# FFN block quantisation: per-block scales moved from GpSimd to the Vector engine, block maxima placed in spare columns of the up-projection PSUM banks

A Trainium2 kernel in raw Bass, reviewed for correctness before it was run.

## The reference

~~~python
import numpy as np
import jax
import jax.numpy as jnp
def _softmax(x, axis=-1):
    return jax.nn.softmax(x, axis=axis)
def _gelu(x):
    return jax.nn.gelu(x, approximate=True)
def _silu(x):
    return jax.nn.silu(x)
def _sigmoid(x):
    return jax.nn.sigmoid(x)
def _layernorm(x, axis=-1, eps=1e-05):
    m = jnp.mean(x, axis=axis, keepdims=True)
    v = jnp.var(x, axis=axis, keepdims=True)
    return (x - m) / jnp.sqrt(v + eps)
def _scatter_add(tgt, idx, src, axis=0):
    return tgt.at[idx].add(src)
def _segment_sum(src, seg, n):
    return jax.ops.segment_sum(src, seg, n)
kernel_name = 'mk_hybrid_d1_jaxref_r8_807b40'
def setup_inputs(seed: int=0):
    np.random.seed(seed)
    _w = jnp.asarray
    def _L0_attn_a_setup():
        import jax, jax.numpy as jnp
        import numpy as np
        H = 16
        DH = 64
        M = 32
        ITERS = 6
        K = 13
        def moore_penrose_inverse(a, iters=ITERS):
            a_abs = jnp.abs(a)
            col = a_abs.sum(axis=-1)
            row = a_abs.sum(axis=-2)
            z = jnp.swapaxes(a, -1, -2) / (jnp.max(col) * jnp.max(row))
            I = jnp.eye(a.shape[-1], dtype=a.dtype)
            for _ in range(iters):
                az = a @ z
                z = 0.25 * z @ (13 * I - az @ (15 * I - az @ (7 * I - az)))
            return z
        key = jax.random.key(seed)
        k1, k2, k3, k4 = jax.random.split(key, 4)
        b, n, dim = (4, 512, 128)
        inner = H * DH
        x = jax.random.normal(k1, (b, n, dim), dtype=jnp.float32)
        w_qkv = jax.random.normal(k2, (dim, 3 * inner), dtype=jnp.float32) * 0.02
        w_conv = jax.random.normal(k3, (H, 1, K, 1), dtype=jnp.float32) * 0.1
        w_fc = jax.random.normal(k4, (inner, dim), dtype=jnp.float32) * 0.02
        b_fc = jnp.zeros((dim,), dtype=jnp.float32)
        return {'x': x, 'w_qkv': w_qkv, 'w_conv': w_conv, 'w_fc': w_fc, 'b_fc': b_fc}
    _L0_attn_a_in = _L0_attn_a_setup()
    def _L0_attn_b_setup():
        import jax, jax.numpy as jnp
        import numpy as np
        from jax import lax
        N_EMBD = 128
        N_HEAD = 16
        HEAD_DIM = N_EMBD // N_HEAD
        EPS = 1e-06
        B, T = (4, 256)
        def _feature_map(x):
            return jax.nn.elu(x) + 1.0
        key = jax.random.key(seed)
        ks = jax.random.split(key, 5)
        scale = 1.0 / np.sqrt(N_EMBD)
        return {'x': jax.random.normal(ks[0], (B, T, N_EMBD), jnp.float32), 'W_attn': jax.random.normal(ks[1], (N_EMBD, 3 * N_EMBD), jnp.float32) * scale, 'b_attn': jax.random.normal(ks[2], (3 * N_EMBD,), jnp.float32) * 0.01, 'W_proj': jax.random.normal(ks[3], (N_EMBD, N_EMBD), jnp.float32) * scale, 'b_proj': jax.random.normal(ks[4], (N_EMBD,), jnp.float32) * 0.01}
    _L0_attn_b_in = _L0_attn_b_setup()
    def _L0_ffn_setup():
        import jax, jax.numpy as jnp
        import numpy as np
        BLOCK = 16
        _GRID = jnp.array([0.0, 0.5, 1.0, 1.5, 2.0, 3.0, 4.0, 6.0], dtype=jnp.float32)
        _MID = jnp.array([0.25, 0.75, 1.25, 1.75, 2.5, 3.5, 5.0], dtype=jnp.float32)
        def fp4_quant_dequant(x):
            shape = x.shape
            xb = x.reshape(shape[:-1] + (shape[-1] // BLOCK, BLOCK))
            scale = jnp.max(jnp.abs(xb), axis=-1, keepdims=True) / 6.0
            scale = jnp.maximum(scale, jnp.float32(1e-12))
            xn = xb / scale
            idx = jnp.searchsorted(_MID, jnp.abs(xn))
            q = _GRID[idx] * jnp.sign(xn) * scale
            return q.reshape(shape)
        def fp4_linear(x, w):
            xq = fp4_quant_dequant(x)
            wq = fp4_quant_dequant(w)
            return jnp.einsum('bsk,nk->bsn', xq, wq)
        key = jax.random.key(seed)
        k1, k2, k3, k4 = jax.random.split(key, 4)
        H, I = (128, 352)
        x = jax.random.normal(k1, (4, 512, H), dtype=jnp.float32)
        w_gate = jax.random.normal(k2, (I, H), dtype=jnp.float32) * 0.02
        w_up = jax.random.normal(k3, (I, H), dtype=jnp.float32) * 0.02
        w_down = jax.random.normal(k4, (H, I), dtype=jnp.float32) * 0.02
        return {'x': x, 'w_gate': w_gate, 'w_up': w_up, 'w_down': w_down}
    _L0_ffn_in = _L0_ffn_setup()
    _d = {'L0_attn_a_x': _L0_attn_a_in['x'], 'L0_attn_a_w_qkv': _L0_attn_a_in['w_qkv'], 'L0_attn_a_w_conv': _L0_attn_a_in['w_conv'], 'L0_attn_a_w_fc': _L0_attn_a_in['w_fc'], 'L0_attn_a_b_fc': _L0_attn_a_in['b_fc'], 'L0_attn_b_W_attn': _L0_attn_b_in['W_attn'], 'L0_attn_b_b_attn': _L0_attn_b_in['b_attn'], 'L0_attn_b_W_proj': _L0_attn_b_in['W_proj'], 'L0_attn_b_b_proj': _L0_attn_b_in['b_proj'], 'L0_ffn_w_gate': _L0_ffn_in['w_gate'], 'L0_ffn_w_up': _L0_ffn_in['w_up'], 'L0_ffn_w_down': _L0_ffn_in['w_down']}
    _x0 = _d['L0_attn_a_x']
    _d['L0_attn_a_x'] = jax.random.normal(jax.random.fold_in(jax.random.key(seed), 1), (2, 2048, 128), dtype=_x0.dtype)
    del _x0
    return _d
def reference(L0_attn_a_x, L0_attn_a_w_qkv, L0_attn_a_w_conv, L0_attn_a_w_fc, L0_attn_a_b_fc, L0_attn_b_W_attn, L0_attn_b_b_attn, L0_attn_b_W_proj, L0_attn_b_b_proj, L0_ffn_w_gate, L0_ffn_w_up, L0_ffn_w_down):
    def _L0_attn_a_ref(x, w_qkv, w_conv, w_fc, b_fc):
        import jax, jax.numpy as jnp
        import numpy as np
        H = 16
        DH = 64
        M = 32
        ITERS = 6
        K = 13
        def moore_penrose_inverse(a, iters=ITERS):
            a_abs = jnp.abs(a)
            col = a_abs.sum(axis=-1)
            row = a_abs.sum(axis=-2)
            z = jnp.swapaxes(a, -1, -2) / (jnp.max(col) * jnp.max(row))
            I = jnp.eye(a.shape[-1], dtype=a.dtype)
            for _ in range(iters):
                az = a @ z
                z = 0.25 * z @ (13 * I - az @ (15 * I - az @ (7 * I - az)))
            return z
        b, n, dim = x.shape
        scale = DH ** (-0.5)
        qkv = x @ w_qkv
        q, k, v = jnp.split(qkv, 3, axis=-1)
        split_heads = lambda t: t.reshape(b, n, H, DH).transpose(0, 2, 1, 3)
        q, k, v = (split_heads(q) * scale, split_heads(k), split_heads(v))
        l = n // M
        q_l = q.reshape(b, H, M, l, DH).sum(axis=3) / l
        k_l = k.reshape(b, H, M, l, DH).sum(axis=3) / l
        sim1 = jnp.einsum('bhid,bhjd->bhij', q, k_l)
        sim2 = jnp.einsum('bhid,bhjd->bhij', q_l, k_l)
        sim3 = jnp.einsum('bhid,bhjd->bhij', q_l, k)
        attn1 = jax.nn.softmax(sim1, axis=-1)
        attn2 = jax.nn.softmax(sim2, axis=-1)
        attn3 = jax.nn.softmax(sim3, axis=-1)
        attn2_inv = moore_penrose_inverse(attn2)
        out = attn1 @ attn2_inv @ (attn3 @ v)
        res = jax.lax.conv_general_dilated(out, w_conv, window_strides=(1, 1), padding=((K // 2, K // 2), (0, 0)), feature_group_count=H, dimension_numbers=('NCHW', 'OIHW', 'NCHW'))
        out = out + res
        out = out.transpose(0, 2, 1, 3).reshape(b, n, H * DH)
        out = out @ w_fc + b_fc
        return out
    def _L0_attn_b_ref(x, W_attn, b_attn, W_proj, b_proj):
        import jax, jax.numpy as jnp
        import numpy as np
        from jax import lax
        N_EMBD = 128
        N_HEAD = 16
        HEAD_DIM = N_EMBD // N_HEAD
        EPS = 1e-06
        B, T = (4, 256)
        def _feature_map(x):
            return jax.nn.elu(x) + 1.0
        Bb, Tt, C = x.shape
        qkv = x @ W_attn + b_attn
        q, k, v = jnp.split(qkv, 3, axis=-1)
        def to_heads(t):
            return t.reshape(Bb, Tt, N_HEAD, HEAD_DIM).transpose(1, 0, 2, 3)
        q = _feature_map(to_heads(q))
        k = _feature_map(to_heads(k))
        v = to_heads(v)
        def step(carry, inp):
            kv, ksum = carry
            qt, kt, vt = inp
            kv = kv + kt[..., :, None] * vt[..., None, :]
            ksum = ksum + kt
            num = jnp.einsum('bhi,bhij->bhj', qt, kv)
            den = jnp.einsum('bhi,bhi->bh', qt, ksum)[..., None] + EPS
            return ((kv, ksum), num / den)
        init = (jnp.zeros((Bb, N_HEAD, HEAD_DIM, HEAD_DIM), x.dtype), jnp.zeros((Bb, N_HEAD, HEAD_DIM), x.dtype))
        _, y = lax.scan(step, init, (q, k, v))
        y = y.transpose(1, 0, 2, 3).reshape(Bb, Tt, C)
        return y @ W_proj + b_proj
    def _L0_ffn_ref(x, w_gate, w_up, w_down):
        import jax, jax.numpy as jnp
        import numpy as np
        BLOCK = 16
        _GRID = jnp.array([0.0, 0.5, 1.0, 1.5, 2.0, 3.0, 4.0, 6.0], dtype=jnp.float32)
        _MID = jnp.array([0.25, 0.75, 1.25, 1.75, 2.5, 3.5, 5.0], dtype=jnp.float32)
        def fp4_quant_dequant(x):
            shape = x.shape
            xb = x.reshape(shape[:-1] + (shape[-1] // BLOCK, BLOCK))
            scale = jnp.max(jnp.abs(xb), axis=-1, keepdims=True) / 6.0
            scale = jnp.maximum(scale, jnp.float32(1e-12))
            xn = xb / scale
            idx = jnp.searchsorted(_MID, jnp.abs(xn))
            q = _GRID[idx] * jnp.sign(xn) * scale
            return q.reshape(shape)
        def fp4_linear(x, w):
            xq = fp4_quant_dequant(x)
            wq = fp4_quant_dequant(w)
            return jnp.einsum('bsk,nk->bsn', xq, wq)
        gate = fp4_linear(x, w_gate)
        y = fp4_linear(x, w_up)
        h = jax.nn.silu(gate) * y
        return fp4_linear(h, w_down)
    x = L0_attn_a_x
    x = x + _L0_attn_a_ref(_layernorm(x, axis=-1), L0_attn_a_w_qkv, L0_attn_a_w_conv, L0_attn_a_w_fc, L0_attn_a_b_fc)
    x = x + _L0_ffn_ref(_layernorm(x, axis=-1), L0_ffn_w_gate, L0_ffn_w_up, L0_ffn_w_down)
    x = x + _L0_attn_b_ref(_layernorm(x, axis=-1), L0_attn_b_W_attn, L0_attn_b_b_attn, L0_attn_b_W_proj, L0_attn_b_b_proj)
    x = x + _L0_ffn_ref(_layernorm(x, axis=-1), L0_ffn_w_gate, L0_ffn_w_up, L0_ffn_w_down)
    return x
_drawn_inputs = setup_inputs
def setup_inputs(seed=0):
    import zlib
    import numpy as np
    out = dict(_drawn_inputs(seed))
    spreads = {'L0_attn_a_b_fc': (0.0, 0.1)}
    factors = {'L0_attn_a_w_qkv': 8.0,
     'L0_attn_a_w_conv': 8.0,
     'L0_attn_a_w_fc': 8.0,
     'L0_attn_b_b_attn': 5.357,
     'L0_attn_b_b_proj': 5.565,
     'L0_ffn_w_gate': 2.859,
     'L0_ffn_w_up': 2.781,
     'L0_ffn_w_down': 2.786}
    for name, (base, spread) in spreads.items():
        noise = np.random.default_rng([zlib.crc32(name.encode()), seed]).standard_normal(out[name].shape)
        drawn = base * np.exp(spread * noise) if base else spread * noise
        out[name] = jnp.asarray(drawn.astype(out[name].dtype))
    for name, factor in factors.items():
        out[name] = (out[name] * factor).astype(out[name].dtype)
    return out
~~~

## The kernel before

This version passed the check below.

Parts that the change does not touch are left out, as marked.

~~~python
from contextlib import ExitStack
import concourse.bass as bass
from concourse import mybir
F32 = mybir.dt.float32
BF16 = mybir.dt.bfloat16
ALU = mybir.AluOpType
ACT = mybir.ActivationFunctionType
AX = mybir.AxisListType.X
P = 128
B, N = 2, 2048
NT = N // P
TILES = B * NT
H, DH, M = 16, 64, 32
SEG = N // M
HM = H * M
KW = 13
HALO = KW // 2
WO = 114
WI = WO + 2 * HALO
NW = 3
GRP = NW * WO
NG = -(-N // GRP)
NPAD = NG * GRP + 2 * HALO
HG = 4
U = HG * B
CH = H * DH // P
ITERS = 6
F = 352
FK = (P, P, F - 2 * P)
BLK = 16
PN = TILES // 2
QN = TILES // 4
FILL = 4
HB, D = 16, 8
QD = 4
QW = QD * P
RG = 4
HR = HB // RG
VW = D + HR * D
RND = 4194304.0
RND_MIN = RND * (1.0 + 2.0 ** -7)
GATE_BANK, X_BANK, T_BANK, OUT_BANK = 0, 7, 5, 5
FRONT_A, FRONT_B, SCORE_BANK, STATE_BANK, NUM_BANK = 7, 0, 1, 5, 6
ATT_FILL = {13: -4, 19: -3, 25: -2, 31: -1}
LIN_FILL = {27: -4, 28: -3, 29: -2, 31: -1}
TIE = 1.0 - 2.0 ** -23
SQ = (RND / 6.0) ** 0.5
def build(nc, x_d, wqkv_d, wqkvT_d, band_d, wfc_d, bfc_d, wattn_d, battn_d, wproj_d, bproj_d,
          wg_d, wu_d, wd_d, eye_d, scaled_eye_d, tri_d, blockmask_d, headones_d, rowhead_d, valid_d, centre_d, out_d):
    with ExitStack() as ctx:
        def sb(name, shape, dt=F32):
            return ctx.enter_context(nc.sbuf_tensor(name, shape, dt))
        class Signals(dict):
            def __missing__(self, name):
                self[name] = ctx.enter_context(nc.semaphore(name))
# ... lines 56 to 60 left out
        X = sb("X", [P, TILES, P])
# ... lines 62 to 72 left out
        AT = arena[:, :].rearrange("p (g n) -> p g n", g=HG)
        XN = part(TILES * P).rearrange("p (t c) -> p t c", c=P)
# ... lines 75 to 79 left out
        XNT = xnt[:, :].rearrange("p (b n) -> p b n", b=B)
# ... lines 81 to 122 left out
        NWT = 6 * P + F
# ... lines 124 to 127 left out
        offset = sb("offset", [P, NWT], BF16)
        blk = sb("blk", [P, 3, NWT // BLK])
        xoff = sb("xoff", [P, QD * P], BF16)
        hoff = [sb("hoff0", [P, 2 * F], BF16), sb("hoff1", [P, 2 * F], BF16)]
        xblk = sb("xblk", [P, 3, QD * P // BLK])
        hblk = [sb("hblk0", [P, 3, 2 * F // BLK]), sb("hblk1", [P, 3, 2 * F // BLK])]
        wattn = sb("wattn", [P, 3 * P])
        bias_v = sb("bias_v", [P, P])
# ... lines 136 to 140 left out
        headones = sb("headones", [P, HB])
        rowhead = sb("rowhead", [P, HR])
        one = sb("one", [P, 1])
        used[0] = 0
        xb = part(QW).rearrange("p (k c) -> p k c", c=P)
        xbT, eq, ek, qk = (part(QW) for _ in range(4))
        phq, phk, kcum, qn = ([part(QW) for _ in range(2)] for _ in range(4))
        pk = [part(QW).rearrange("p (k c) -> p k c", c=P) for _ in range(2)]
        masked = [part(HB * P).rearrange("p (h t) -> p h t", t=P) for _ in range(2)]
        raw = part(2 * QW)
        den, rden = (part(QD * HB).rearrange("p (k h) -> p k h", h=HB) for _ in range(2))
        rdenB = part(QW)
        state, ynT = ([part(P) for _ in range(2)] for _ in range(2))
        qbd = [t[:, :].rearrange("p (h t) -> p h t", t=QW) for t in (wqkv, sb("qbd1", [P, HR * QW]))]
        vbd = [t[:, 0:QD * HB * VW].rearrange("p (k n) -> p k n", k=QD) for t in (early0, early1)]
        ps = ctx.enter_context(nc.psum_tensor("ps", [P, 8, 512], F32))
        psf = ps[:, :, :].rearrange("p a b -> p (a b)")
        def banks(k, n, width):
            return psf[:, k * 512:(k + n) * 512].rearrange("p (u n) -> p u n", n=width)
        def ffn_tiles(p, n):
            return p * TILES + n
        def ffn_pairs(p, n):
            return p * PN + n
        def ffn_quads(p, n):
            return p * QN + n
        def x_bank(q):
            return T_BANK if q > 0 else GATE_BANK
        def up_banks(r):
            return ps[:, 1 + 2 * (r % 2):3 + 2 * (r % 2), 0:F]
        def lin_states(n):
            return n - n // NT if n > 0 else 0
        block = ctx.enter_context(nc.Block())
        @block.sync
        def _(sp):
            xv = x_d.rearrange("b (t p) c -> p (b t) c", p=P)
            for q in range(TILES // QD):
                sp.dma_start(X[:, q * QD:(q + 1) * QD, :], xv[:, q * QD:(q + 1) * QD, :]).then_inc(s[f"x_loaded{q}"], 16)
            sp.wait_ge(s["wn_zeroed"], 1)
            for j, w in enumerate((wg_d, wu_d)):
                sp.dma_start(wn[:, 3 * j * P:(3 * j + 2) * P].rearrange("p (c n) -> p c n", n=P),
                             w[0:2 * P, :].rearrange("(c p) n -> p c n", p=P)).then_inc(s["ffn_loaded"], 16)
                sp.dma_start(wn[0:FK[2], (3 * j + 2) * P:(3 * j + 3) * P], w[2 * P:F, :]).then_inc(s["ffn_loaded"], 16)
            sp.dma_start(wn[:, 6 * P:NWT], wd_d).then_inc(s["ffn_loaded"], 16)
            for t, d in ((eye, eye_d), (kI, scaled_eye_d), (valid, valid_d), (tri, tri_d), (blockmask, blockmask_d),
                         (headones, headones_d), (rowhead, rowhead_d),
                         (centre, centre_d)):
                sp.dma_start(t[tuple(slice(None) for _ in t.shape)], d).then_inc(s["consts_loaded"], 16)
            sp.dma_start(wqkv[:, :], wqkv_d[:, 0:2 * H * DH]).then_inc(s["a_loaded"], 16)
            sp.dma_start(wqkvT, wqkvT_d.rearrange("(c p) n -> p c n", p=P)).then_inc(s["a_loaded"], 16)
            sp.dma_start(wfc[:, :, :], wfc_d.rearrange("(c p) n -> p c n", p=P)).then_inc(s["a_loaded"], 16)
            sp.dma_start(bfc[:, :], bfc_d.rearrange("(a n) -> a n", a=1).to_broadcast([P, P])).then_inc(s["a_loaded"], 16)
            sp.dma_start(band[:, :, :], band_d).then_inc(s["a_loaded"], 16)
            sp.dma_start(wattn[:, :], wattn_d).then_inc(s["b_loaded"], 16)
            for k in range(2):
                sp.dma_start(bias_qk[:, k:k + 1], battn_d[k * P:(k + 1) * P].rearrange("(p a) -> p a", a=1)).then_inc(s["b_loaded"], 16)
            sp.dma_start(bias_v[:, :], battn_d[2 * P:3 * P].rearrange("(a n) -> a n", a=1).to_broadcast([P, P])).then_inc(s["b_loaded"], 16)
            sp.dma_start(wproj[:, :], wproj_d).then_inc(s["b_loaded"], 16)
            sp.dma_start(bproj[:, :], bproj_d.rearrange("(a n) -> a n", a=1).to_broadcast([P, P])).then_inc(s["b_loaded"], 16)
            ov = out_d.rearrange("b (t p) c -> p (b t) c", p=P)
            for k in range(QN):
                sp.wait_ge(s["f_x_done"], ffn_pairs(1, 2 * k + 2))
                sp.dma_start(ov[:, QD * k:QD * (k + 1), :], X[:, QD * k:QD * (k + 1), :]).then_inc(s["stored"], 16)
            sp.wait_ge(s["stored"], 16 * QN)
        @block.gpsimd
        def _(g):
            tt = nc.gpsimd.tensor_tensor
            def blocks(t):
                return t.rearrange("p (k j) -> p k j", j=BLK)
            def ffn(p):
                def scales(name, b, n):
                    g.wait_ge(s[name + "_absmax"], n)
                    nc.gpsimd.tensor_scalar(out=b[:, 2, :], in0=b[:, 0, :], scalar1=1.0 / 6.0, scalar2=1e-12, op0=ALU.mult,
                                            op1=ALU.max).then_inc(s[name + "_scale"], 1)
                def quantise_x(q):
                    n = ffn_quads(p, q)
                    g.wait_ge(s["fx_moved"], n + 1)
                    need(g, "fx_quant", n)
                    tt(out=xgrid, in0=xmoved, in1=xoff[:, :], op=ALU.subtract).then_inc(s["fx_grid"], 1)
                    g.wait_ge(s["fx_grid"], n + 1)
                    need(g, "fx_T", n)
                    tt(out=blocks(xquant.rearrange("p k c -> p (k c)")), in0=blocks(xgrid),
                       in1=xblk[:, 2, :].unsqueeze(2).broadcast_to([P, QD * P // BLK, BLK]), op=ALU.mult).then_inc(s["fx_quant"], 1)
                def quantise_h(r):
                    n, k = ffn_pairs(p, r), r % 2
                    g.wait_ge(s["fh_moved"], n + 1)
                    need(g, "fh_quant", n)
                    tt(out=hgrid, in0=hmoved[k], in1=hoff[k][:, :], op=ALU.subtract).then_inc(s["fh_grid"], 1)
                    g.wait_ge(s["fh_grid"], n + 1)
                    need(g, "fh_T", n - 1)
                    tt(out=blocks(hquant[k].rearrange("p k n -> p (k n)")), in0=blocks(hgrid),
                       in1=hblk[k][:, 2, :].unsqueeze(2).broadcast_to([P, 2 * F // BLK, BLK]), op=ALU.mult).then_inc(s["fh_quant"], 1)
                def residual(r):
                    g.wait_ge(s["f_down_copied"], ffn_pairs(p, r + 1))
                    tt(out=X[:, 2 * r:2 * r + 2, :], in0=X[:, 2 * r:2 * r + 2, :], in1=down[r % 2],
                       op=ALU.add).then_inc(s["f_x_done"], 1)
                def step(r):
                    q = (r + FILL) // 2
                    if r % 2 == 0 and q < QN:
                        need(g, "fx_quant", ffn_quads(p, q))
                        scales("fx", xblk, ffn_quads(p, q + 1))
                    if 0 <= r < PN:
                        need(g, "fh_quant", ffn_pairs(p, r - 1))
                        scales("fh", hblk[r % 2], ffn_pairs(p, r + 1))
                    if 0 <= r - 1 < PN:
                        quantise_h(r - 1)
                    if r % 2 and q < QN:
                        quantise_x(q)
                    if p == 0 and 0 <= r - 3 < PN:
                        residual(r - 3)
                    if p == 0 and r >= 6 and r % 2 == 0:
                        layernorm_moments(2, (r - 6) // 2)
                return step
            g.memset(wn, 0.0).then_inc(s["wn_zeroed"], 1)
            for b in range(B):
                g.memset(XNT[:, b, 0:HALO], 0.0)
                g.memset(XNT[:, b, HALO + N:NPAD], 0.0)
            for k, c in enumerate((1e-5, -0.5, -1.0, RND * 4.0 / 3.0)):
                g.memset(lnc[:, k:k + 1], c)
            g.memset(ones[:, :], 1.0)
            g.memset(qbd_in, 0.0)
            g.memset(kbd_in, 0.0)
            g.memset(a_bd, 0.0)
            g.memset(one[:, :], 1.0).then_inc(s["filled"], 1)
            g.wait_ge(s["filled"], 1)
            def layernorm_moments(p, q):
                g.wait_ge(s["stats_done"], p * TILES + (q + 1) * QD)
                tiles = slice(q * QD, (q + 1) * QD)
                def const(k):
                    return lnc[:, k:k + 1].broadcast_to([P, QD])
                steps = ((0, mv[:, tiles, 1], const(0), ALU.add), (1, ln[:, 0, tiles], const(1), ALU.pow),
                         (2, mv[:, tiles, 0], const(2), ALU.mult), (3, ln[:, 2, tiles], ln[:, 1, tiles], ALU.mult))
                for k, (o, i0, i1, op) in enumerate(steps):
                    if k in (1, 3):
# ... lines 274 to 279 left out
            g.wait_ge(s["w_grid"], 1)
            tt(out=blocks(wq), in0=blocks(wn), in1=blk[:, 2, :].unsqueeze(2).broadcast_to([P, NWT // BLK, BLK]),
               op=ALU.mult).then_inc(s["w_quant"], 1)
            g.wait_ge(s["a_loaded"], 16 * 5)
            g.wait_ge(s["consts_loaded"], 16 * 8)
            tt(out=band[:, :, :], in0=band[:, :, :], in1=centre[:, :].unsqueeze(1).broadcast_to([WI, H, WO]),
               op=ALU.add).then_inc(s["band_done"], 1)
            g.wait_ge(s["xn_done"], TILES)
            tt(out=X[:, :, :], in0=X[:, :, :], in1=bfc[:, :].unsqueeze(1).broadcast_to([P, TILES, P]),
               op=ALU.add).then_inc(s["bfc_added"], 1)
            for k, name in enumerate(("mh_done", "w3_done")):
# ... lines 291 to 293 left out
            def lin_norm(q):
                g.wait_ge(s["moment_step"], 2 * TILES + (q + 1) * QD)
                need(g, "lin_xT_done", q)
                for k in range(QD):
                    t = q * QD + k
                    last = nc.gpsimd.tensor_scalar(out=xb[:, k, :], in0=X[:, t, :], scalar1=rstd[:, t:t + 1],
                                                   scalar2=shift[:, t:t + 1], op0=ALU.mult, op1=ALU.add)
                last.then_inc(s["lin_xb_done"], 1)
                g.wait_ge(s["lin_xb_done"], q + 1)
                tt(out=X[:, q * QD:(q + 1) * QD, :], in0=X[:, q * QD:(q + 1) * QD, :],
                   in1=bproj[:, :].unsqueeze(1).broadcast_to([P, QD, P]), op=ALU.add).then_inc(s["lin_bias_added"], 1)
            def lin_cap(q, t, ready, done):
                g.wait_ge(s[ready], q + 1)
                nc.gpsimd.tensor_scalar(out=t, in0=t, scalar1=1.0, scalar2=0.0, op0=ALU.min, op1=ALU.max).then_inc(s[done], 1)
            def lin_qk(q):
                g.wait_ge(s["lin_kcum_done"], q + 1)
                need(g, "lin_den_done", q)
                tt(out=qk, in0=phq[q % 2], in1=kcum[q % 2], op=ALU.mult).then_inc(s["lin_qk_done"], 1)
            def lin_select(n):
                g.wait_ge(s["lin_raw_copied"], n + 1)
# ... lines 314 to 356 left out
        def _(a):
# ... lines 358 to 455 left out
            def ffn(p):
# ... lines 457 to 492 left out
                def offset_h(r):
                    n = ffn_pairs(p, r)
                    a.wait_ge(s["fh_ratio"], n + 1)
                    need(a, "fh_grid", n - 1)
                    act(hoff[r % 2][:, :].rearrange("p (k n) -> p k n", k=2), up_banks(r), ACT.Abs, scale=RND).then_inc(s["fh_abs"], 1)
                def step(r):
                    q = (r + FILL) // 2
# ... lines 500 to 562 left out
            for n in range(TILES):
# ... lines 564 to 576 left out
                if n in LIN_FILL:
                    if LIN_FILL[n] == -FILL:
                        a.wait_ge(s["lin_qn_done"], QN)
                    step1(LIN_FILL[n])
            for r in range(PN + 3):
                step1(r)
        @block.vector
        def _(v):
# ... lines 585 to 590 left out
            def normalise_quad(q):
                v.wait_ge(s["moment_step"], (q + 1) * QD)
                for t in range(q * QD, (q + 1) * QD):
                    ts(out=XN[:, t, :], in0=X[:, t, :], scalar1=rstd[:, t:t + 1], scalar2=shift[:, t:t + 1],
                       op0=ALU.mult, op1=ALU.add).then_inc(s["xn_done"], 1)
            for q in range(TILES // QD):
                v.wait_ge(s[f"x_loaded{q}"], 16)
# ... lines 598 to 603 left out
            def by_block(t):
                return t.rearrange("p (k j) -> p k j", j=BLK)
            reduce(out=blk[:, 0, :], in_=by_block(wn), axis=AX, op=ALU.max, apply_absolute_value=True).then_inc(s["w_chain"], 1)
            v.wait_ge(s["w_chain"], 1)
            ts(out=blk[:, 2, :], in0=blk[:, 0, :], scalar1=1.0 / 6.0, scalar2=1e-12, op0=ALU.mult,
               op1=ALU.max).then_inc(s["w_chain"], 1)
            v.wait_ge(s["w_chain"], 2)
            recip(out=blk[:, 1, :], in_=blk[:, 2, :]).then_inc(s["w_chain"], 1)
            v.wait_ge(s["w_chain"], 3)
            stt(out=by_block(kv), in0=by_block(wn), scalar=TIE, in1=blk[:, 1, :].unsqueeze(2).broadcast_to([P, NWT // BLK, BLK]),
                op0=ALU.mult, op1=ALU.mult).then_inc(s["w_chain"], 1)
            v.wait_ge(s["w_abs"], 1)
            ts(out=offset[:, :], in0=offset[:, :], scalar1=RND_MIN, scalar2=None, op0=ALU.max).then_inc(s["w_chain"], 1)
            v.wait_ge(s["w_chain"], 5)
            tt(out=prod, in0=kv, in1=offset[:, :], op=ALU.add).then_inc(s["w_chain"], 1)
            for b in range(B):
                v.wait_ge(s["xnT_copied"], NT // 4 * (b + 1))
                reduce(out=xl[:, b, :], in_=XNT[:, b, HALO:HALO + N].rearrange("p (m l) -> p m l", l=SEG),
                       axis=AX, op=ALU.add).then_inc(s["landmark_sums"], 1)
            v.wait_ge(s["sim2_done"], 1)
            for c in range(4):
# ... lines 625 to 627 left out
            v.wait_ge(s["sim2_copied"], 1)
            reduce(out=a2s[:, 0, :], in_=a2[:, :, :], axis=AX, op=ALU.max).then_inc(s["a2_chain"], 1)
            v.wait_ge(s["a2_chain"], 1)
            tt(out=a2[:, :, :], in0=a2[:, :, :], in1=a2s[:, 0, :].unsqueeze(2).broadcast_to([P, U, M]),
               op=ALU.subtract).then_inc(s["a2_shifted"], 1)
            v.wait_ge(s["a2_exp"], 1)
            reduce(out=a2s[:, 1, :], in_=a2[:, :, :], axis=AX, op=ALU.add).then_inc(s["a2_chain"], 1)
            v.wait_ge(s["a2_chain"], 2)
            recip(out=a2s[:, 2, :], in_=a2s[:, 1, :]).then_inc(s["a2_chain"], 1)
            v.wait_ge(s["a2_chain"], 3)
            tt(out=a2[:, :, :], in0=a2[:, :, :], in1=a2s[:, 2, :].unsqueeze(2).broadcast_to([P, U, M]),
               op=ALU.mult).then_inc(s["a2_chain"], 1)
            v.wait_ge(s["a2_chain"], 4)
            v.wait_ge(s["filled"], 1)
            for c in range(4):
                last = copy(out=a_bd[32 * c:32 * c + 32, :, 32 * c:32 * c + 32], in_=a2[32 * c:32 * c + 32, :, :])
            last.then_inc(s["abd_done"], 1)
            reduce(out=a2s[:, 3, :], in_=a2[:, :, :], axis=AX, op=ALU.add).then_inc(s["a2_chain"], 1)
            v.wait_ge(s["a2_chain"], 5)
            reduce(out=small[:, 0:1], in_=a2s[:, 3, :], axis=AX, op=ALU.max).then_inc(s["a2_chain"], 1)
            v.wait_ge(s["aT_copied"], 1)
            reduce(out=a2s[:, 4, :], in_=aT_bd, axis=AX, op=ALU.add).then_inc(s["a2_chain"], 1)
            v.wait_ge(s["a2_chain"], 7)
            reduce(out=small[:, 1:2], in_=a2s[:, 4, :], axis=AX, op=ALU.max).then_inc(s["sums_done"], 1)
            v.wait_ge(s["sums_rows_done"], 1)
            reduce(out=row[:, 0:2], in_=ps[0:1, 6, 0:2 * P].rearrange("p (k n) -> p k n", n=P), axis=AX,
                   op=ALU.max).then_inc(s["a2_chain"], 1)
            v.wait_ge(s["a2_chain"], 8)
            tt(out=row[:, 2:3], in0=row[:, 0:1], in1=row[:, 1:2], op=ALU.mult).then_inc(s["a2_chain"], 1)
            v.wait_ge(s["a2_chain"], 9)
            recip(out=row[:, 3:4], in_=row[:, 2:3]).then_inc(s["norm_done"], 1)
# ... lines 659 to 661 left out
            ts(out=z, in0=aT_bd, scalar1=small[:, 2:3], scalar2=None, op0=ALU.mult)
            ts(out=zT[:, :, :], in0=a_bd, scalar1=small[:, 2:3], scalar2=None, op0=ALU.mult).then_inc(s["z0_done"], 1)
            with v.Fori(0, ITERS) as i:
                for hf in range(2):
# ... lines 666 to 668 left out
                for stage, done in ((1, "U_done"), (2, "V_done")):
                    for hf in range(2):
                        v.wait_ge(s[done], 2 * i + hf + 1)
                        tt(out=t1[:, 4 * hf:4 * hf + 4, :], in0=kI[:, stage, :].unsqueeze(1).broadcast_to([P, 4, P]),
                           in1=banks(4 + hf, 1, P), op=ALU.subtract).then_inc(s[f"poly{stage}"], 1)
                for hf in range(2):
                    v.wait_ge(s["zT_done"], 2 * i + hf + 1)
                    ts(out=zT[:, 4 * hf:4 * hf + 4, :], in0=banks(6 + hf, 1, P), scalar1=0.25, scalar2=None,
                       op0=ALU.mult).then_inc(s["zT_copied"], 1)
            def att3_max(n, b):
                v.wait_ge(s["s3_done"], n + 1)
                reduce(out=m3[:, 0, b:b + 1], in_=psf[:, 0:N], axis=AX, op=ALU.max, negate=True).then_inc(s["s3_max"], 1)
            def att3_copies(n, b):
                for k in (0, 2):
                    v.wait_ge(s["p3T_done"], 4 * n + k + 1)
                    ts(out=P3T[:, 4 * k:4 * k + 4, :], in0=banks(4, 1, P), scalar1=1.0, scalar2=None,
                       op0=ALU.mult).then_inc(s["p3T_copied_dve"], 1)
                v.wait_ge(s["s3_exp"], n + 1)
                recip(out=m3[:, 2, b:b + 1], in_=m3[:, 1, b:b + 1]).then_inc(s["s3_recip"], 1)
# ... lines 688 to 696 left out
            def att1(n, i):
                v.wait_ge(s["s1_done"], n + 1)
                reduce(out=r1[:, 0, :], in_=psf[0:WI, 0:NW * HM].rearrange("p (k m) -> p k m", m=M), axis=AX,
                       op=ALU.max).then_inc(s["s1_max"], 1)
                v.wait_ge(s["s1_max"], n + 1)
                def heads(t):
                    return t.rearrange("p (h m) -> p h m", m=M)
                def spread(k, w):
                    return r1[:, k, w * H:(w + 1) * H].unsqueeze(2).broadcast_to([WI, H, M])
                for w in range(NW):
                    tt(out=heads(S1v[:, w, :]), in0=heads(ps[0:WI, w, :]), in1=spread(0, w),
                       op=ALU.subtract).then_inc(s["s1_shifted"], 1)
                for w in range(NW):
                    v.wait_ge(s["s1_exp"], NW * n + w + 1)
                    reduce(out=r1[:, 1, w * H:(w + 1) * H], in_=heads(S1v[:, w, :]), axis=AX,
                           op=ALU.add).then_inc(s["s1_sum"], 1)
                v.wait_ge(s["s1_sum"], NW * n + NW)
                recip(out=r1[:, 2, :], in_=r1[:, 1, :]).then_inc(s["s1_recip"], 1)
                v.wait_ge(s["s1_recip"], n + 1)
                tt(out=r1[:, 3, :].rearrange("p (w h) -> p w h", h=H),
                   in0=r1[:, 2, :].rearrange("p (w h) -> p w h", h=H),
                   in1=valid[:, bass.ds(i * NW, NW)].unsqueeze(2).broadcast_to([WI, NW, H]),
                   op=ALU.mult).then_inc(s["s1_scale"], 1)
                v.wait_ge(s["s1_scale"], n + 1)
                need(v, "conv_done", n)
                for w in range(NW):
                    tt(out=heads(A1v[:, w, :]), in0=heads(S1v[:, w, :]), in1=spread(3, w),
                       op=ALU.mult).then_inc(s["a1_done"], 1)
            for b in range(B):
                att1(b * NG, 0)
                with v.Fori(1, NG) as i:
                    att1(i + b * NG, i)
            def att_out(n):
                v.wait_ge(s["att_out_done"], n + 1)
                tt(out=X[:, n, :], in0=ps[:, OUT_BANK + n % 2, 0:P], in1=X[:, n, :], op=ALU.add).then_inc(s["att_x_done"], 1)
            def ffn(p):
                def pair(t):
                    return t.rearrange("p (k n) -> p k n", k=2)
                def blocks(t):
                    return t.rearrange("p k (b j) -> p k b j", j=BLK)
                def inverse(name, b, n):
                    v.wait_ge(s[name + "_scale"], n + 1)
                    recip(out=b[:, 1, :], in_=b[:, 2, :]).then_inc(s[name + "_inverse"], 1)
                def x_blocks():
                    return ps[:, X_BANK:X_BANK + 1, :]
                def absmax_x(q):
                    n = ffn_quads(p, q)
                    v.wait_ge(s["fx_norm"], n + 1)
                    reduce(out=xblk[:, 0, :].unsqueeze(1), in_=blocks(x_blocks()), axis=AX, op=ALU.max,
                           apply_absolute_value=True).then_inc(s["fx_absmax"], 1)
                def ratio_x(q):
                    n = ffn_quads(p, q)
                    inverse("fx", xblk, n)
                    v.wait_ge(s["fx_inverse"], n + 1)
                    stt(out=blocks(x_blocks()), in0=blocks(x_blocks()), scalar=TIE,
                        in1=xblk[:, 1, :].unsqueeze(1).unsqueeze(3).broadcast_to([P, 1, QD * P // BLK, BLK]), op0=ALU.mult,
                        op1=ALU.mult).then_inc(s["fx_ratio"], 1)
                def clamp(name, off, n):
                    v.wait_ge(s[name + "_abs"], n + 1)
                    ts(out=off[:, :], in0=off[:, :], scalar1=RND_MIN, scalar2=None, op0=ALU.max).then_inc(s[name + "_offset"], 1)
                def move_x(q):
                    n = ffn_quads(p, q)
                    clamp("fx", xoff, n)
                    v.wait_ge(s["fx_offset"], n + 1)
                    need(v, "fx_grid", n)
                    tt(out=xmoved, in0=ps[:, X_BANK, :], in1=xoff[:, :], op=ALU.add).then_inc(s["fx_moved"], 1)
                def gated(t):
                    n = ffn_tiles(p, t)
                    v.wait_ge(s["f_silu"], n + 1)
                    v.wait_ge(s["f_up"], n + 1)
                    up = up_banks(t // 2)[:, t % 2, :]
                    tt(out=up, in0=up, in1=sil[t % 2], op=ALU.mult).then_inc(s["f_h"], 1)
                def absmax_h(r):
                    v.wait_ge(s["f_h"], ffn_tiles(p, 2 * r + 2))
                    reduce(out=pair(hblk[r % 2][:, 0, :]), in_=blocks(up_banks(r)), axis=AX, op=ALU.max,
                           apply_absolute_value=True).then_inc(s["fh_absmax"], 1)
                def ratio_h(r):
                    n = ffn_pairs(p, r)
                    v.wait_ge(s["fh_inverse"], n + 1)
                    stt(out=blocks(up_banks(r)), in0=blocks(up_banks(r)), scalar=TIE,
                        in1=pair(hblk[r % 2][:, 1, :]).unsqueeze(3).broadcast_to([P, 2, F // BLK, BLK]), op0=ALU.mult,
                        op1=ALU.mult).then_inc(s["fh_ratio"], 1)
                def move_h(r):
                    n = ffn_pairs(p, r)
                    clamp("fh", hoff[r % 2], n)
                    v.wait_ge(s["fh_offset"], n + 1)
                    need(v, "fh_grid", n - 1)
                    tt(out=pair(hmoved[r % 2]), in0=up_banks(r), in1=pair(hoff[r % 2][:, :]), op=ALU.add).then_inc(s["fh_moved"], 1)
                def residual(r):
                    v.wait_ge(s["f_down"], ffn_pairs(p, r + 1))
                    tt(out=X[:, 2 * r:2 * r + 2, :], in0=ps[:, T_BANK + 1, 0:2 * P].rearrange("p (k c) -> p k c", k=2),
                       in1=X[:, 2 * r:2 * r + 2, :], op=ALU.add).then_inc(s["f_x_done"], 1)
                def step(r):
                    q = (r + FILL) // 2
                    if 0 <= r < PN:
                        gated(2 * r)
                        gated(2 * r + 1)
                        absmax_h(r)
                    if r % 2 == 0 and q < QN:
                        absmax_x(q)
                    if r % 2 and q < QN:
                        move_x(q)
                    if p == 1 and 0 <= r - 2 < PN:
                        residual(r - 2)
                    if 0 <= r < PN:
                        inverse("fh", hblk[r % 2], ffn_pairs(p, r))
                        ratio_h(r)
                    if r % 2 == 0 and q < QN:
                        ratio_x(q)
                    if p == 0 and 0 <= r - 4 < PN:
                        v.wait_ge(s["f_x_done"], ffn_pairs(p, r - 3))
                        tile_stats(2, 2 * r - 8)
                        tile_stats(2, 2 * r - 7)
                    if 0 <= r < PN:
                        move_h(r)
                return step
            step0, step1 = ffn(0), ffn(1)
            def lin_phi(q):
                v.wait_ge(s["lin_eq_capped"], q + 1)
                need(v, "lin_qk_done", q - 1)
                stt(out=phq[q % 2], in0=ps[:, FRONT_B, :], scalar=bias_qk[:, 2:3], in1=eq, op0=ALU.add,
                    op1=ALU.max).then_inc(s["lin_phq_done"], 1)
                v.wait_ge(s["lin_ek_capped"], q + 1)
                need(v, "lin_s23_done", (q - 1) * QD)
                stt(out=phk[q % 2], in0=ps[:, FRONT_A, :], scalar=bias_qk[:, 3:4], in1=ek, op0=ALU.add,
                    op1=ALU.max).then_inc(s["lin_phk_done"], 1)
            def lin_scan(q):
                v.wait_ge(s["lin_phk_done"], q + 1)
                need(v, "lin_qk_done", q - 1)
                fresh = q % (NT // QD) == 0
                if not fresh:
                    v.wait_ge(s["lin_kcum_done"], q)
                nc.vector.tensor_tensor_scan(out=kcum[q % 2], data0=one[:, 0:1].broadcast_to([P, QW]), data1=phk[q % 2],
                                             initial=0.0 if fresh else kcum[1 - q % 2][:, QW - 1:QW], op0=ALU.mult,
                                             op1=ALU.add).then_inc(s["lin_kcum_done"], 1)
            def lin_v(q):
# ... lines 833 to 835 left out
                tt(out=vbd[q % 2].rearrange("p k (h w) -> p k h w", w=VW)[:, :, :, 0:D],
                   in0=ps[:, FRONT_B, :].rearrange("p (k h j) -> p k h j", k=QD, j=D),
                   in1=bias_v[:, :].rearrange("p (h j) -> p h j", j=D).unsqueeze(1).broadcast_to([P, QD, HB, D]),
                   op=ALU.add).then_inc(s["lin_v_copied"], 1)
            def lin_den(q):
                v.wait_ge(s["lin_den_done"], q + 1)
                ts(out=den, in0=ps[:, FRONT_B, 0:QD * HB].rearrange("p (k h) -> p k h", h=HB), scalar1=1e-6, scalar2=None,
                   op0=ALU.add).then_inc(s["lin_den_copied"], 1)
                v.wait_ge(s["lin_den_copied"], q + 1)
                need(v, "lin_rden_spread", q)
                recip(out=rden, in_=den).then_inc(s["lin_rden_done"], 1)
            def lin_qbd(q):
                v.wait_ge(s["lin_rdenT_done"], q + 1)
                need(v, "lin_num_done", (q - 1) * QD)
                tt(out=qn[q % 2], in0=ps[:, FRONT_A, :], in1=phq[q % 2], op=ALU.mult).then_inc(s["lin_qn_done"], 1)
                v.wait_ge(s["lin_qn_done"], q + 1)
                for h in range(HR):
                    last = ts(out=qbd[q % 2][:, h, :], in0=qn[q % 2], scalar1=rowhead[:, h:h + 1], scalar2=None, op0=ALU.mult)
                last.then_inc(s["lin_qbd_done"], 1)
            def lin_mask(n):
                v.wait_ge(s["lin_s01_done"], n + 1)
                need(v, "lin_num_done", n - 1)
                tt(out=masked[n % 2][:, 0:8, :], in0=psf[:, SCORE_BANK * QW:(SCORE_BANK + 2) * QW].rearrange("p (h t) -> p h t", t=P),
                   in1=tri[:, :].unsqueeze(1).broadcast_to([P, 8, P]), op=ALU.mult).then_inc(s["lin_masked_dve"], 1)
            def lin_state(n):
                v.wait_ge(s["lin_state_added"], lin_states(n + 1))
                need(v, "lin_num_done", n)
                tt(out=state[(n + 1) % 2], in0=ps[:, STATE_BANK, 0:P], in1=blockmask[:, :], op=ALU.mult).then_inc(s["lin_state_copied"], 1)
            def lin_out(n):
                v.wait_ge(s["lin_proj_done"], n + 1)
# ... lines 866 to 871 left out
            v.wait_ge(s["vbd_zeroed"], 2)
            ts(out=bias_qk[:, 2:4], in0=bias_qk[:, 0:2], scalar1=1.0, scalar2=None, op0=ALU.add).then_inc(s["lin_bias_qk"], 1)
            v.wait_ge(s["lin_bias_qk"], 1)
            v.wait_ge(s["bfc_added"], 1)
# ... lines 876 to 922 left out
        def _(pe):
# ... lines 924 to 1086 left out
            def ffn(p):
                def x_transposes(q, r):
                    n = ffn_quads(p, q)
                    pe.wait_ge(s["fx_quant"], n + 1)
                    need(pe, "fh_T_copied", 2 * ffn_pairs(p, min(max(r - 1, 0), PN)))
                    for k in range(QD):
                        last = tp(ps[:, x_bank(q), k * P:(k + 1) * P], xquant[:, k, :], eye[:, :])
                    last.then_inc(s["fx_T"], 1)
                def gate_up(t):
                    n, r = ffn_tiles(p, t), t // 2
                    pe.wait_ge(s["fx_T_copied"], ffn_quads(p, t // QD + 1))
                    need(pe, "f_silu", n)
                    x = xT[t // QD % 2][:, t % QD, :]
                    mm(ps[:, GATE_BANK, 0:F], x, wguT[:, 0:F], start=True, stop=True).then_inc(s["f_gate"], 1)
                    need(pe, "fh_moved", ffn_pairs(p, max(r - 1, 0)))
                    mm(up_banks(r)[:, t % 2, :], x, wguT[:, F:2 * F], start=True, stop=True).then_inc(s["f_up"], 1)
                def h_transposes(r):
                    n = ffn_pairs(p, r)
                    pe.wait_ge(s["fh_quant"], n + 1)
                    need(pe, "fx_T_copied", ffn_quads(p, min((r + 5) // 2, QN)))
                    need(pe, "fh_T_copied", 2 * n)
# ... lines 1108 to 1210 left out
            for r in range(PN + 3):
# ... lines 1212 to 1214 left out
                if r == 13:
                    pe.wait_ge(s["fx_moved"], ffn_quads(0, QN))
                    lin_transposes(0)
                if r == 14:
# ... lines 1219 to 1224 left out
                if r == 17:
                    lin_rdenT(0)
            pe.wait_ge(s["fh_moved"], ffn_pairs(0, PN))
            lin_scores(0)
            lin_transposes(1)
            pe.wait_ge(s["f_down_copied"], PN)
            for n in range(TILES):
                q, phase = (n + 1) // QD + 1, (n + 1) % QD
# ... lines 1233 to 1255 left out
_OUT = (B, N, P)
def kernel(**inputs):
# ... lines 1258 to 1271 left out
    rowhead = np.tile(np.kron(np.eye(HR), np.ones((D, 1))), (RG, 1))
# ... lines 1273 to 1284 left out
    args = {f"{k}_d": nc.dram_tensor(f"in_{k}", a.shape, mybir.dt.from_np(a.dtype), kind="ExternalInput").ap()
            for k, a in arrays.items()}
    out = nc.dram_tensor("out", _OUT, F32, kind="ExternalOutput").ap()
# ... lines 1288 to 1291 left out
~~~

## The change

The change takes the short per-block scale computation (largest magnitude / 6, floored at 1e-12) off GpSimd and puts it on the Vector engine, next to the reciprocal that consumes it, so each quantisation step loses a Vector → GpSimd → Vector round trip. The block maxima are written to columns 352 and up of the up-projection banks, which the matmuls leave free, and read back from there. During the fill steps, when those banks belong to another phase, the x maxima stay in `xblk[:, 0, :]`. The x scale is computed ahead of `ratio_h`, so the Vector engine is finished with the bank before ScalarE reads it.

~~~diff
--- before.py
+++ after.py
@@ -164,10 +164,10 @@
         def ffn_quads(p, n):
             return p * QN + n
         def x_bank(q):
             return T_BANK if q > 0 else GATE_BANK
-        def up_banks(r):
-            return ps[:, 1 + 2 * (r % 2):3 + 2 * (r % 2), 0:F]
+        def up_banks(r, start=0, width=F):
+            return ps[:, 1 + 2 * (r % 2):3 + 2 * (r % 2), start:start + width]
         def lin_states(n):
             return n - n // NT if n > 0 else 0
         block = ctx.enter_context(nc.Block())
         @block.sync
@@ -206,12 +206,8 @@
             tt = nc.gpsimd.tensor_tensor
             def blocks(t):
                 return t.rearrange("p (k j) -> p k j", j=BLK)
             def ffn(p):
-                def scales(name, b, n):
-                    g.wait_ge(s[name + "_absmax"], n)
-                    nc.gpsimd.tensor_scalar(out=b[:, 2, :], in0=b[:, 0, :], scalar1=1.0 / 6.0, scalar2=1e-12, op0=ALU.mult,
-                                            op1=ALU.max).then_inc(s[name + "_scale"], 1)
                 def quantise_x(q):
                     n = ffn_quads(p, q)
                     g.wait_ge(s["fx_moved"], n + 1)
                     need(g, "fx_quant", n)
@@ -234,14 +230,8 @@
                     tt(out=X[:, 2 * r:2 * r + 2, :], in0=X[:, 2 * r:2 * r + 2, :], in1=down[r % 2],
                        op=ALU.add).then_inc(s["f_x_done"], 1)
                 def step(r):
                     q = (r + FILL) // 2
-                    if r % 2 == 0 and q < QN:
-                        need(g, "fx_quant", ffn_quads(p, q))
-                        scales("fx", xblk, ffn_quads(p, q + 1))
-                    if 0 <= r < PN:
-                        need(g, "fh_quant", ffn_pairs(p, r - 1))
-                        scales("fh", hblk[r % 2], ffn_pairs(p, r + 1))
                     if 0 <= r - 1 < PN:
                         quantise_h(r - 1)
                     if r % 2 and q < QN:
                         quantise_x(q)
@@ -733,21 +723,29 @@
                 def pair(t):
                     return t.rearrange("p (k n) -> p k n", k=2)
                 def blocks(t):
                     return t.rearrange("p k (b j) -> p k b j", j=BLK)
-                def inverse(name, b, n):
+                def inverse(name, b, largest, n, free):
+                    v.wait_ge(s[name + "_absmax"], n + 1)
+                    need(v, name + "_quant", free)
+                    ts(out=b[:, 2, :], in0=largest, scalar1=1.0 / 6.0, scalar2=1e-12, op0=ALU.mult,
+                       op1=ALU.max).then_inc(s[name + "_scale"], 1)
                     v.wait_ge(s[name + "_scale"], n + 1)
                     recip(out=b[:, 1, :], in_=b[:, 2, :]).then_inc(s[name + "_inverse"], 1)
+                def largest_x(q):
+                    r = 2 * q - FILL
+                    return up_banks(r, F, QD * P // BLK)[:, 1, :] if r >= 0 else xblk[:, 0, :]
+                def largest_h(r):
+                    return up_banks(r, F, 2 * F // BLK)[:, 0, :]
                 def x_blocks():
                     return ps[:, X_BANK:X_BANK + 1, :]
                 def absmax_x(q):
                     n = ffn_quads(p, q)
                     v.wait_ge(s["fx_norm"], n + 1)
-                    reduce(out=xblk[:, 0, :].unsqueeze(1), in_=blocks(x_blocks()), axis=AX, op=ALU.max,
+                    reduce(out=largest_x(q).unsqueeze(1), in_=blocks(x_blocks()), axis=AX, op=ALU.max,
                            apply_absolute_value=True).then_inc(s["fx_absmax"], 1)
                 def ratio_x(q):
                     n = ffn_quads(p, q)
-                    inverse("fx", xblk, n)
                     v.wait_ge(s["fx_inverse"], n + 1)
                     stt(out=blocks(x_blocks()), in0=blocks(x_blocks()), scalar=TIE,
                         in1=xblk[:, 1, :].unsqueeze(1).unsqueeze(3).broadcast_to([P, 1, QD * P // BLK, BLK]), op0=ALU.mult,
                         op1=ALU.mult).then_inc(s["fx_ratio"], 1)
@@ -767,9 +765,9 @@
                     up = up_banks(t // 2)[:, t % 2, :]
                     tt(out=up, in0=up, in1=sil[t % 2], op=ALU.mult).then_inc(s["f_h"], 1)
                 def absmax_h(r):
                     v.wait_ge(s["f_h"], ffn_tiles(p, 2 * r + 2))
-                    reduce(out=pair(hblk[r % 2][:, 0, :]), in_=blocks(up_banks(r)), axis=AX, op=ALU.max,
+                    reduce(out=pair(largest_h(r)), in_=blocks(up_banks(r)), axis=AX, op=ALU.max,
                            apply_absolute_value=True).then_inc(s["fh_absmax"], 1)
                 def ratio_h(r):
                     n = ffn_pairs(p, r)
                     v.wait_ge(s["fh_inverse"], n + 1)
@@ -798,9 +796,12 @@
                         move_x(q)
                     if p == 1 and 0 <= r - 2 < PN:
                         residual(r - 2)
                     if 0 <= r < PN:
-                        inverse("fh", hblk[r % 2], ffn_pairs(p, r))
+                        inverse("fh", hblk[r % 2], largest_h(r), ffn_pairs(p, r), ffn_pairs(p, r - 1))
+                    if r % 2 == 0 and q < QN:
+                        inverse("fx", xblk, largest_x(q), ffn_quads(p, q), ffn_quads(p, q))
+                    if 0 <= r < PN:
                         ratio_h(r)
                     if r % 2 == 0 and q < QN:
                         ratio_x(q)
                     if p == 0 and 0 <= r - 4 < PN:
~~~

## The check

The check is the build for the chip, then a run in the instruction-level simulator with its race detector on. The run must end, and the outputs must be finite and agree with the reference within bounds. The ways it can end:

A. it passes
B. a data race: two accesses to the same memory (SBUF, PSUM or DRAM) that nothing orders, a PSUM bank conflict among them
C. a semaphore race: a wait that different increments can meet, or an increment or clear that is not ordered with a wait and can change what the wait sees
D. deadlock or hang: instructions wait on each other for ever, whether the build finds the cycle, the simulator stops, or the run times out
E. NaN or inf turns up in an output or on the way
F. wrong values: finite, but they differ from the reference by more than the check allows
G. a read of memory that was never written or still holds another tile's data, or an access out of bounds
H. the build refuses the kernel: no space, an operand or instruction that the hardware rules do not allow, or a check of the builder such as low-precision accumulation
I. the chip stops the program with an error

## The review, before the run

The riskiest part is new Vector traffic in banks 1 to 3, which TensorE and ScalarE also use.

**Columns.** `largest_h` takes 2·352/16 = 44 columns, 352 to 395. `largest_x` takes 512/16 = 32 columns, 352 to 383. Both lie inside the 512 fp32 columns of one bank. `gate_up` writes 0 to 351 only. A `start=True` matmul clears written-bits of the bank, not data (Trainium skill, "PSUM — Partial Sum Buffer"). Every maximum is read before the next such matmul anyway.

**`largest_h(r)`, bank 1 or 3.**
- `absmax_h(r)` waits for `f_h` at 2r+2, so both up matmuls of the pair have finished.
- The next TensorE write to this bank pair is pair r+2, behind `need(pe, "fh_moved", ...)` at r+1, which is `move_h(r)`.
- The scale read is earlier on Vector, and the reciprocal waits for `fh_scale`.
- ScalarE's `offset_h(r)` waits for `fh_ratio`, which follows.

**`largest_x(q)`, bank 2.**
- With r = 2q−4, q = 0 and 1 give r = −4 and −2 and use SBUF. This matters because the score banks are still in use in the linear-attention fill.
- q = 2..7 give r = 0, 2, ..., 10, always bank 2. `absmax_x` follows `absmax_h(r)` in that step, so TensorE is done there.
- This is the place that deserves the least trust. ScalarE reads banks 1 and 2 as soon as `ratio_h(r)` signals, so an x-scale read left inside `ratio_x` would collide in bank 2.
- The new order is `inverse("fh")`, `inverse("fx")`, `ratio_h`. The reciprocal in `inverse("fx")` waits for `fx_scale`, so the PSUM read has completed before `ratio_h` is issued.
- Earlier readers of bank 2 (`offset_h(r-2)`) finished before `move_h(r-2)`.

**Reuse of scale rows.**
- GpSimd reads `xblk[:, 2]` in `quantise_x`. Vector rewrites it for q after `fx_quant` reaches p·8+q, so q−1 is finished.
- `hblk[r % 2][:, 2]` was last read by `quantise_h(r-2)`, and the wait is p·16+r−1. At p=1, r=0 that is 15, exactly pair 14 of the first pass.
- At p=0, r=0 the count is −1, the same argument the old GpSimd code gave `need`.
- Row 1 is rewritten only after the previous ratio was consumed through `fx_abs` or `fh_abs`.

**GpSimd reads of new scales.** `quantise_x` and `quantise_h` wait for `fx_moved` and `fh_moved`, which come after scale, reciprocal and ratio on Vector.

**Deadlock.**
- At step r, Vector needs `quantise_h(r-2)` and, for even r, `quantise_x(q-1)`. Both belong to GpSimd step r−1 and use `move_h(r-2)` and `move_x(q-1)`, already issued by Vector.
- `quantise_x(q-1)` needs the transposes of quad q−2. Tiles 2r and 2r+1 belong to that quad, so `gate_up` could not have run without them.
- The old `fh_scale` at even r already sat behind the same x quantisation, so no stricter cycle appears.
- `layernorm_moments(2, ...)` at GpSimd step r−2 needs Vector statistics from step r−3.

**Semaphores.** Each scale, inverse and absmax semaphore still has one increment per quad or pair, now all from Vector. Waits use n+1 with n advancing by one.

**Lost transitive order.** GpSimd no longer stops at `absmax`, and Vector no longer learns of GpSimd progress through `scale`. The remaining hazards have their own waits: `fx_grid` and `fh_grid` on moved data, `f_x_done` on statistics. ScalarE's reuse of `xoff` still follows from `fx_ratio` behind `fx_quant`. Hidden arena aliases in the linear-attention overlap are a small residual risk.

**Shapes and legality.** The reduce outputs are [P, 2, 22] and [P, 1, 32], matching the inputs. Writes are fp32. Each scale instruction has at most one PSUM tensor input. No uninitialised column is read.

**Numerics.** The arithmetic and constants are unchanged and stay in fp32.

Chances: A 91%, B 4%, C 1%, D 1%, E 0.5%, F 1%, G 0.5%, H 0.5%, I 0.5%.

Forecast: A

## The result

The version passed the check. It also gave the right result on a Trainium2 chip.

## An earlier try

An earlier version of this change failed with a data race:

~~~text
PsumBankConflict: PSUM bank conflict (core 0): Activation READ(ps) and the earlier DVE READ(ps) both use PSUM bank 2, partitions 0-31, and nothing orders them: the earlier instruction is DVE instruction #468 and engine Activation is only synchronized with DVE instructions through #467. Two engines may not access one 2048-byte PSUM bank within the same 32-partition quadrant at the same time, reads included and whether or not their bytes overlap (here partitions 0-127 on DVE and 0-127 on Activation): the bank is one single-ported RAM per partition and the hardware does not arbitrate. On trn2 the NEFF runs to completion and NRT reports TRAINIUM_NC_ERROR_TYPE_PSUM_COLLISION (NRT_EXEC_COMPLETED_WITH_ERR, code 1004), a colliding read can return corrupted data and a colliding Activation or DVE write is mostly dropped; measured for every pairing of a PE write, an Activation read or write and a DVE read or write in one block, clean across quadrants and across banks. Order the two with a semaphore wait, or put them on different banks. (neuron-cc's scheduler fences such pairs, in a pass concourse does not run; Tile serializes the accesses to each PSUM bank.)
[cut]
~~~

From that version to this one:

~~~diff
--- before.py
+++ after.py
@@ -739,19 +739,18 @@
                 def x_blocks():
                     return ps[:, X_BANK:X_BANK + 1, :]
                 def absmax_x(q):
                     n = ffn_quads(p, q)
                     v.wait_ge(s["fx_norm"], n + 1)
                     reduce(out=largest_x(q).unsqueeze(1), in_=blocks(x_blocks()), axis=AX, op=ALU.max,
                            apply_absolute_value=True).then_inc(s["fx_absmax"], 1)
                 def ratio_x(q):
                     n = ffn_quads(p, q)
-                    inverse("fx", xblk, largest_x(q), n, n)
                     v.wait_ge(s["fx_inverse"], n + 1)
                     stt(out=blocks(x_blocks()), in0=blocks(x_blocks()), scalar=TIE,
                         in1=xblk[:, 1, :].unsqueeze(1).unsqueeze(3).broadcast_to([P, 1, QD * P // BLK, BLK]), op0=ALU.mult,
                         op1=ALU.mult).then_inc(s["fx_ratio"], 1)
                 def clamp(name, off, n):
                     v.wait_ge(s[name + "_abs"], n + 1)
                     ts(out=off[:, :], in0=off[:, :], scalar1=RND_MIN, scalar2=None, op0=ALU.max).then_inc(s[name + "_offset"], 1)
                 def move_x(q):
                     n = ffn_quads(p, q)
@@ -793,18 +792,21 @@
                         absmax_h(r)
                     if r % 2 == 0 and q < QN:
                         absmax_x(q)
                     if r % 2 and q < QN:
                         move_x(q)
                     if p == 1 and 0 <= r - 2 < PN:
                         residual(r - 2)
                     if 0 <= r < PN:
                         inverse("fh", hblk[r % 2], largest_h(r), ffn_pairs(p, r), ffn_pairs(p, r - 1))
+                    if r % 2 == 0 and q < QN:
+                        inverse("fx", xblk, largest_x(q), ffn_quads(p, q), ffn_quads(p, q))
+                    if 0 <= r < PN:
                         ratio_h(r)
                     if r % 2 == 0 and q < QN:
                         ratio_x(q)
                     if p == 0 and 0 <= r - 4 < PN:
                         v.wait_ge(s["f_x_done"], ffn_pairs(p, r - 3))
                         tile_stats(2, 2 * r - 8)
                         tile_stats(2, 2 * r - 7)
                     if 0 <= r < PN:
                         move_h(r)
~~~

## Which parts matter

Each of these was run through the same check:

- the change without its part at lines 210 to 213 (from `def scales(name, b, n):`) of the kernel before: passed the check

## Why

The version passed the check and gave the right result on the chip. The earlier try shows which ordering the pass rests on.

**The x maxima in bank 2.** For q = 2 to 7, `largest_x(q)` has r = 0 to 10 in even steps. `up_banks(r, F, ...)[:, 1, :]` is then bank 2, columns 352 to 383. ScalarE reads banks 1 and 2 in `offset_h(r)` once `a.wait_ge(s["fh_ratio"], n + 1)` passes, and that increment sits on the `stt` of `ratio_h(r)`.

In the earlier try, `ratio_x` began with `inverse("fx", xblk, largest_x(q), n, n)`. That came after `ratio_h(r)` on Vector, so the scale's PSUM read followed the signal that lets ScalarE in. The report matches: an Activation read and a DVE read in bank 2, with Activation synchronised only through the instruction just before the DVE read. The bytes differ, but the rule goes by bank and quadrant.

The fix calls `inverse("fx", ...)` before `ratio_h(r)`. Its reciprocal waits for `fx_scale`, which the PSUM-reading `ts` increments. The read has therefore finished before Vector issues the `stt` that signals `fh_ratio`. That move is the whole difference between the two versions, so it decides the outcome.

**The h maxima in bank 1 or 3.** `inverse("fh", ...)` stood before `ratio_h(r)` in both versions, so the same argument holds. TensorE returns to the bank pair at pair r+2, behind `need(pe, "fh_moved", ffn_pairs(p, max(r - 1, 0)))`, which is `move_h(r)`.

**Two maxima in one bank pair.** Both start at column 352, but h uses slot 0 and x uses slot 1. With both in slot 0, `absmax_x` would overwrite part of the h maxima before `inverse("fh", ...)` read them, and values would go wrong (not run).

**The fill steps.** At r = −4 and −2 the x maxima go to `xblk[:, 0, :]`. Python gives −4 % 2 = 0, so without the condition they would land in bank 2. `lin_mask` shows that scores use `SCORE_BANK` and the bank after it, which are banks 1 and 2. Fill steps −4 and −2 of pass 1 are listed at tiles 27 and 29 of that phase, so a conflict would be expected (not run).

**Scale rows.** GpSimd used to test `fx_quant` and `fh_quant` before writing row 2. Vector now does this with `need(v, name + "_quant", free)`. Dropping it could let Vector rewrite a row that GpSimd's `quantise_x` or `quantise_h` still reads (not run).

**Waiting.** The old Vector code already waited for a GpSimd scale that stood behind these same tests. At even r from 0 to 10, the old `fh` scale also followed the `fx` scale on GpSimd. Placing both before `ratio_h` therefore adds no dependency that was not there already.

**The part left out.** Leaving `def scales` in place also passed. Its calls are gone, so this shows only that deleting the helper is tidying.

**Not settled.** No run isolates the fill condition, the slot choice or the `need` on the scale rows. Much of the TensorE and ScalarE code is left out above. For that code the race detector's silence is the evidence. No timing is shown, so any gain in speed is open.

## On a chip

The version gave the right result on a Trainium2 chip, so correctness was confirmed there for that run; speed was not shown. In general, the Trainium skill's page "PSUM — Partial Sum Buffer" says that the hardware does not arbitrate bank collisions and that reads near the edge of an overlap can be wrong without an error, so the ordering shown by the race detector is a stronger assurance than one correct chip run.

## The review in hindsight

The review was right, and the step that decided it was this: "The reciprocal in `inverse("fx")` waits for `fx_scale`, so the PSUM read has completed before `ratio_h` is issued." It had already said that "an x-scale read left inside `ratio_x` would collide in bank 2", and that is the conflict the earlier try reported: same bank, same pair of engines. It reached this by computing the bank for q = 2 to 7 and by treating two reads at different columns as a conflict.

The deadlock paragraph also holds. Its remark that the old `fh_scale` already sat behind the x quantisation is borne out by the removed GpSimd lines, where the `fx` call precedes the `fh` call. The residual risk it left, hidden arena aliases, did not show in the run. There is no real flaw to name.

## What to carry to other kernels

When scratch values move into spare columns of a PSUM bank, list every instruction that reads or writes that bank, not just those columns: two engines reading disjoint columns of one 32-partition quadrant with nothing to order them still conflict. Find the semaphore that lets the next engine in, and make sure the last scratch access comes before the compute instruction that increments it, on the same engine. Here, moving one call ahead of that signalling instruction turned a bank conflict into a pass.
